# Slot rescheduling of the bank_w projections: V parts one slot earlier, their Vector tails one slot later, with a new order of work on Scalar, Vector and Tensor

A Trainium2 kernel in raw Bass, reviewed for correctness before it was run.

## The reference

~~~python
import numpy as np
import jax
import jax.numpy as jnp
def _softmax(x, axis=-1):
    return jax.nn.softmax(x, axis=axis)
def _gelu(x):
    return jax.nn.gelu(x, approximate=True)
def _silu(x):
    return jax.nn.silu(x)
def _sigmoid(x):
    return jax.nn.sigmoid(x)
def _layernorm(x, axis=-1, eps=1e-05):
    m = jnp.mean(x, axis=axis, keepdims=True)
    v = jnp.var(x, axis=axis, keepdims=True)
    return (x - m) / jnp.sqrt(v + eps)
def _scatter_add(tgt, idx, src, axis=0):
    return tgt.at[idx].add(src)
def _segment_sum(src, seg, n):
    return jax.ops.segment_sum(src, seg, n)
kernel_name = 'mk_conv_seq_d2_conv_nchw512_r4_6c5825'
def setup_inputs(seed: int=0):
    np.random.seed(seed)
    _w = jnp.asarray
    def _rec_inputs():
        import jax
        import jax.numpy as jnp
        _gk = jax.random.key(seed)
        x = -0.0003929 + 0.9999 * jax.random.normal(jax.random.fold_in(_gk, 1), (32, 128, 32, 32), jnp.float32)
        return x
    x = _rec_inputs()
    def _L0_conv_setup():
        import jax, jax.numpy as jnp
        import numpy as np
        GROUPS = 32
        EPS = 1e-05
        def _group_norm(x, w, b):
            B, C, H, W = x.shape
            xg = x.reshape(B, GROUPS, C // GROUPS, H, W)
            mean = xg.mean(axis=(2, 3, 4), keepdims=True)
            var = xg.var(axis=(2, 3, 4), keepdims=True)
            xg = (xg - mean) * jax.lax.rsqrt(var + EPS)
            return xg.reshape(B, C, H, W) * w[None, :, None, None] + b[None, :, None, None]
        key = jax.random.key(seed)
        ks = jax.random.split(key, 7)
        B, C, H, W = (32, 128, 32, 32)
        x = jax.random.normal(ks[0], (B, C, H, W), dtype=jnp.float32)
        gn_w = jnp.ones((C,), dtype=jnp.float32)
        gn_b = jnp.zeros((C,), dtype=jnp.float32)
        qkv_w = jax.random.normal(ks[1], (3 * C, C), dtype=jnp.float32) * C ** (-0.5)
        qkv_b = jax.random.normal(ks[2], (3 * C,), dtype=jnp.float32) * 0.02
        proj_w = jax.random.normal(ks[3], (C, C), dtype=jnp.float32) * C ** (-0.5)
        proj_b = jax.random.normal(ks[4], (C,), dtype=jnp.float32) * 0.02
        return {'x': x, 'gn_w': gn_w, 'gn_b': gn_b, 'qkv_w': qkv_w, 'qkv_b': qkv_b, 'proj_w': proj_w, 'proj_b': proj_b}
    _L0_conv_all = _L0_conv_setup()
    _L0_conv_in = {k: v for k, v in _L0_conv_all.items() if k in ('gn_w', 'gn_b', 'qkv_w', 'qkv_b', 'proj_w', 'proj_b')}
    del _L0_conv_all
    def _L1_conv_setup():
        import jax, jax.numpy as jnp
        import numpy as np
        B, C, H, W = (4, 128, 16, 16)
        CQK = C // 8
        key = jax.random.key(seed)
        ks = jax.random.split(key, 8)
        s = 0.05
        return {'x': jax.random.normal(ks[0], (B, C, H, W), dtype=jnp.float32), 'Wq': jax.random.normal(ks[1], (CQK, C), dtype=jnp.float32) * s, 'bq': jax.random.normal(ks[2], (CQK,), dtype=jnp.float32) * s, 'Wk': jax.random.normal(ks[3], (CQK, C), dtype=jnp.float32) * s, 'bk': jax.random.normal(ks[4], (CQK,), dtype=jnp.float32) * s, 'Wv': jax.random.normal(ks[5], (C, C), dtype=jnp.float32) * s, 'bv': jax.random.normal(ks[6], (C,), dtype=jnp.float32) * s, 'gamma': jax.random.normal(ks[7], (1,), dtype=jnp.float32)}
    _L1_conv_all = _L1_conv_setup()
    _L1_conv_in = {k: v for k, v in _L1_conv_all.items() if k in ('Wq', 'bq', 'Wk', 'bk', 'Wv', 'bv', 'gamma')}
    del _L1_conv_all
    return {'x': x, 'L0_conv_gn_w': _L0_conv_in['gn_w'], 'L0_conv_gn_b': _L0_conv_in['gn_b'], 'L0_conv_qkv_w': _L0_conv_in['qkv_w'], 'L0_conv_qkv_b': _L0_conv_in['qkv_b'], 'L0_conv_proj_w': _L0_conv_in['proj_w'], 'L0_conv_proj_b': _L0_conv_in['proj_b'], 'L1_conv_Wq': _L1_conv_in['Wq'], 'L1_conv_bq': _L1_conv_in['bq'], 'L1_conv_Wk': _L1_conv_in['Wk'], 'L1_conv_bk': _L1_conv_in['bk'], 'L1_conv_Wv': _L1_conv_in['Wv'], 'L1_conv_bv': _L1_conv_in['bv'], 'L1_conv_gamma': _L1_conv_in['gamma']}
def reference(x, L0_conv_gn_w, L0_conv_gn_b, L0_conv_qkv_w, L0_conv_qkv_b, L0_conv_proj_w, L0_conv_proj_b, L1_conv_Wq, L1_conv_bq, L1_conv_Wk, L1_conv_bk, L1_conv_Wv, L1_conv_bv, L1_conv_gamma):
    import jax
    import jax.numpy as jnp
    def _L0_conv_ref(x, gn_w, gn_b, qkv_w, qkv_b, proj_w, proj_b):
        import jax, jax.numpy as jnp
        import numpy as np
        GROUPS = 32
        EPS = 1e-05
        def _group_norm(x, w, b):
            B, C, H, W = x.shape
            xg = x.reshape(B, GROUPS, C // GROUPS, H, W)
            mean = xg.mean(axis=(2, 3, 4), keepdims=True)
            var = xg.var(axis=(2, 3, 4), keepdims=True)
            xg = (xg - mean) * jax.lax.rsqrt(var + EPS)
            return xg.reshape(B, C, H, W) * w[None, :, None, None] + b[None, :, None, None]
        B, C, H, W = x.shape
        h = _group_norm(x, gn_w, gn_b).reshape(B, C, H * W)
        qkv = jnp.einsum('oc,bcn->bon', qkv_w, h) + qkv_b[None, :, None]
        q, k, v = jnp.split(qkv, 3, axis=1)
        scale = C ** (-0.5)
        attn = jax.nn.softmax(jnp.einsum('bcn,bcm->bnm', q, k) * scale, axis=-1)
        h = jnp.einsum('bcm,bnm->bcn', v, attn)
        h = jnp.einsum('oc,bcn->bon', proj_w, h) + proj_b[None, :, None]
        return x + h.reshape(B, C, H, W)
    def _L1_conv_ref(x, Wq, bq, Wk, bk, Wv, bv, gamma):
        import jax, jax.numpy as jnp
        import numpy as np
        B, C, H, W = (4, 128, 16, 16)
        CQK = C // 8
        b, c, h, w = x.shape
        hw = h * w
        q = jnp.einsum('bchw,dc->bdhw', x, Wq) + bq[None, :, None, None]
        k = jnp.einsum('bchw,dc->bdhw', x, Wk) + bk[None, :, None, None]
        v = jnp.einsum('bchw,dc->bdhw', x, Wv) + bv[None, :, None, None]
        q = q.reshape(b, -1, hw)
        k = k.reshape(b, -1, hw)
        v = v.reshape(b, -1, hw)
        attn = jax.nn.softmax(jnp.einsum('bdi,bdj->bij', q, k), axis=-1)
        out = jnp.einsum('bcj,bij->bci', v, attn).reshape(b, c, h, w)
        return gamma[0] * out + x
    def _gn(v, G=32, eps=1e-05):
        B_, C_, H_, W_ = v.shape
        g = v.reshape(B_, G, C_ // G, H_, W_)
        m = jnp.mean(g, axis=(2, 3, 4), keepdims=True)
        s = jnp.var(g, axis=(2, 3, 4), keepdims=True)
        return ((g - m) / jnp.sqrt(s + eps)).reshape(v.shape)
    def _ln_c(v, eps=1e-06):
        m = jnp.mean(v, axis=1, keepdims=True)
        s = jnp.var(v, axis=1, keepdims=True)
        return (v - m) / jnp.sqrt(s + eps)
    def _ln_t(v, eps=1e-05):
        m = jnp.mean(v, axis=-1, keepdims=True)
        s = jnp.var(v, axis=-1, keepdims=True)
        return (v - m) / jnp.sqrt(s + eps)
    def _to_tokens(v):
        B_, C_, H_, W_ = v.shape
        return v.reshape(B_, C_, H_ * W_).transpose(0, 2, 1)
    def _from_tokens(t, like):
        B_, C_, H_, W_ = like.shape
        return t.transpose(0, 2, 1).reshape(B_, C_, H_, W_)
    x = _L0_conv_ref(x, L0_conv_gn_w, L0_conv_gn_b, L0_conv_qkv_w, L0_conv_qkv_b, L0_conv_proj_w, L0_conv_proj_b)
    x = _L1_conv_ref(x, L1_conv_Wq, L1_conv_bq, L1_conv_Wk, L1_conv_bk, L1_conv_Wv, L1_conv_bv, L1_conv_gamma)
    return x
_drawn_inputs = setup_inputs
def setup_inputs(seed=0):
    import zlib
    import numpy as np
    out = dict(_drawn_inputs(seed))
    spreads = {'L0_conv_gn_w': (1.0, 0.2), 'L0_conv_gn_b': (0.0, 0.1)}
    factors = {'L0_conv_proj_b': 2.794,
     'L1_conv_Wq': 8.0,
     'L1_conv_bq': 8.0,
     'L1_conv_Wk': 8.0,
     'L1_conv_bk': 8.0,
     'L1_conv_Wv': 8.0,
     'L1_conv_bv': 8.0}
    for name, (base, spread) in spreads.items():
        noise = np.random.default_rng([zlib.crc32(name.encode()), seed]).standard_normal(out[name].shape)
        drawn = base * np.exp(spread * noise) if base else spread * noise
        out[name] = jnp.asarray(drawn.astype(out[name].dtype))
    for name, factor in factors.items():
        out[name] = (out[name] * factor).astype(out[name].dtype)
    return out
~~~

## The kernel before

This version passed the check below.

Parts that the change does not touch are left out, as marked.

~~~python
from contextlib import ExitStack
import math
import concourse.bass as bass
from concourse import mybir
F32 = mybir.dt.float32
F16 = mybir.dt.float16
ALU = mybir.AluOpType
ACT = mybir.ActivationFunctionType
AX = mybir.AxisListType
IMAGES = 32
C = 128
N = 1024
HALF = 512
TILES = N // C
PER_HALF = TILES // 2
CQK = C // 8
GROUP = C // 32
EPS = 1e-5
W_UP = 64.0
P_UP = 4096.0
BN = 6
RING = 4
VW = C + 2
GN_STEPS = 7
ROOT_STEPS = 4
K_SIDE, Q_SIDE = 1, 0
PARTS = (K_SIDE, K_SIDE, Q_SIDE, Q_SIDE)
TURNED = (slice(0, C), slice(C, 2 * C))
X_BUFS = 3
PAIRED = 2
SWING, ATTEND, ADD = (1, 0), 3, 4
FIRST_SLOT = -16
SETUP_QK, SETUP_V, SETUP_FOLD, SETUP_QK1, SET_UP = -8, -5, (0, 1), 2, 3
BIASED = -6
def start0(n):
    return n * TILES // 2 if n < PAIRED else (n - PAIRED // 2) * TILES
def start1(n):
    early = start0(PAIRED) + 1 + n * TILES
    return early if n < IMAGES - PAIRED else start1(IMAGES - PAIRED - 1) + TILES + (n - IMAGES + PAIRED) * TILES // 2
LAST_SLOT = start1(IMAGES - 1) + TILES // 2 + ADD
class Tile:
    def __init__(self, layer, n, t, lane, slot):
        self.layer, self.n, self.t, self.lane, self.slot = layer, n, t, lane, slot
        self.p = n % 2
def tiles_of_lane(lane):
    tiles = []
    for layer, start, paired in ((0, start0, range(PAIRED)), (1, start1, range(IMAGES - PAIRED, IMAGES))):
        for n in range(IMAGES):
            for t in range(TILES):
                if n in paired and t % 2 == lane:
                    tiles.append(Tile(layer, n, t, lane, start(n) + t // 2))
                elif n not in paired and layer == lane:
                    tiles.append(Tile(layer, n, t, lane, start(n) + t))
    tiles.sort(key=lambda tile: tile.slot)
    for i, tile in enumerate(tiles):
        tile.i = i
    return tiles
LANES = [tiles_of_lane(lane) for lane in range(2)]
TILE_AT = [{tile.slot: tile for tile in tiles} for tiles in LANES]
class Steps:
    def __init__(self, *parts, first={}):
        steps = [(offset(n) if callable(offset) else start0(n) + offset, n, part)
                 for n in range(IMAGES) for part, offset in enumerate(first.get(n, parts))]
        steps.sort(key=lambda step: step[0])
        self.number = {step[1:]: i + 1 for i, step in enumerate(steps)}
        self.slots = {}
        for slot, n, part in steps:
            self.slots.setdefault(slot, []).append((Image(n), part))
    def at(self, slot):
        return self.slots.get(slot, [])
    def count(self, n, part):
        return self.number[n, part]
class Image:
    def __init__(self, n):
        self.n, self.p = n, n % 2
    def at_least(self, n):
        return self.n >= n
LOADS = Steps(-16)
LOADS_LEFT = -11
STATS = Steps(-12, -11, first={1: (-11, -11), 2: (-9, -9)})
GN = Steps(-10, -9, first={2: (-8, -7)})
ROOT, H_FULL = Steps(-8, first={1: (-9,), 2: (-6,)}), Steps(-7, first={1: (-8,), 2: (-5,)})
H_HEAD, H_TAIL = Steps(-7, first={2: (-5,)}), Steps(-6, first={1: (-7,), 2: (-4,)})
X_BIAS = Steps(-5, first={0: (2,), 1: (1,), 2: (0,), 3: (-4,)})
QK = Steps(-5, -4, -3, 0, first={0: (-5, -4, -3, 0), 1: (-4, -3, -2, -1), 2: (-4, -3, -2, 0)})
QK_SPLIT = Steps(-4, -3, -2, 1, first={0: (-5, -4, -3, 0), 1: (-3, -2, -1, 0), 2: (-3, -2, -1, 1)})
H_TAIL_FIRST = -6
V_SLOTS = {1: (-1, 0)}
QK1_SLOTS = {0: (6, 7), 1: (8, 11), IMAGES - 1: (10, 11)}
V1_SLOTS = {0: (8, 11), 1: (9, 10), IMAGES - 1: (13, 14)}
V, QK1, V1 = (0, 1), (2, 3), (4, 5)
W = Steps(1, 2, 11, 15, 12, 14,
          first={n: V_SLOTS.get(n, (1, 2)) + QK1_SLOTS.get(n, (11, 15)) + V1_SLOTS.get(n, (12, 14))
                 for n in (0, 1, IMAGES - 1)})
QK1_COPY = Steps(12, 16, first={n: tuple(slot + 1 for slot in QK1_SLOTS[n]) for n in QK1_SLOTS})
X1_BIAS = Steps(15, first={0: (9,), IMAGES - 1: (12,)})
STORE = Steps(lambda n: start1(n) + 9, lambda n: start1(n) + 13,
              first={n: (lambda n: start1(n) + 6, lambda n: start1(n) + 8)
                     for n in range(IMAGES - PAIRED, IMAGES)})
def every_slot(body, first, end=LAST_SLOT + 1):
    for slot in range(first, end):
        body(slot)
def build(nc, x, gn_w, gn_b, qkv_w, qkv_b, proj_w, proj_b, Wq, bq, Wk, bk, Wv, bv, gamma, out):
    ctx = ExitStack()
    with ctx:
        def sb(name, shape, dt=F32):
            return ctx.enter_context(nc.sbuf_tensor(name, shape, dt))
        def ps(name, shape):
            return ctx.enter_context(nc.psum_tensor(name, shape, F32))
        def sem(name):
            return ctx.enter_context(nc.semaphore(name))
        x_img = x.rearrange("b c h w -> b c (h w)")
        out_img = out.rearrange("b c h w -> b c (h w)")
        ident = sb("ident", [C, C])
        group_mean = sb("group_mean", [C, C])
        w_qkv = sb("w_qkv", [C, 3, C])
        w_proj = sb("w_proj", [C, C])
        w_vproj_t = sb("w_proj_t", [C, C])
        w_head = sb("w_head", [C, 3, C], F16)
        w_tail = sb("w_tail", [C, 3, C], F16)
        w1_qk = sb("w1_qk", [2 * CQK, C])
        w1_qk_t = sb("w1_qk_t", [C, 2, C])
        w1_v = sb("w1_v", [C, C])
        w1_v_t = sb("w1_v_t", [C, C])
        gnw = sb("gnw", [C, 1])
        gnb = sb("gnb", [C, 1])
        b_q = sb("b_q", [C, 1])
        b_k = sb("b_k", [C, 1])
        b_v = sb("b_v", [C, 1])
        b_proj = sb("b_proj", [C, 1])
        bias0 = sb("bias0", [C, 1])
        b1_qk = sb("b1_qk", [C, 2])
        b1_masked = sb("b1_masked", [C, 2])
        masks = sb("masks", [C, 2])
        mask_parts = sb("mask_parts", [C, 4])
        b1_v = sb("b1_v", [C, 1])
        gam = sb("gam", [C, 1])
        gam_bv = sb("gam_bv", [C, 1])
        x_raw = sb("x_raw", [C, X_BUFS, N])
        xb = sb("xb", [C, 2, N])
        stats = sb("stats", [C, 2, BN])
        mv = sb("mv", [C, 2])
        minus_half = sb("minus_half", [C, 1])
# ... lines 144 to 219 left out
        def qk_bank(im, j):
            if im.n == 0 and j in (1, 2):
                return scores[1][:, (j - 1) * HALF:j * HALF]
            return bank_t[:, :] if im.n else bank_w[:, :]
        def two_before(tile):
            return LANES[tile.lane][tile.i - 2] if tile.i >= 2 else None
        @block.sync
        def _(sp):
# ... lines 228 to 247 left out
            def body(slot):
                for im, _ in LOADS.at(slot):
                    load_x(im)
                if tile := TILE_AT[0].get(slot - SWING[0]):
                    swing(tile)
                for im, h in STORE.at(slot):
                    store_y(im, h)
                if tile := TILE_AT[1].get(slot - SWING[1]):
                    swing(tile)
            load_x(Image(0))
# ... lines 258 to 263 left out
            for h in range(2):
                for r in range(8):
                    src = bk if (r < 4) == (h == 0) else bq
                    sp.dma_start(b1_qk[r * CQK:(r + 1) * CQK, h:h + 1], col(src)).then_inc(b1_loaded, 16)
            every_slot(body, LOADS_LEFT)
# ... lines 269 to 271 left out
        def _(pool):
# ... lines 273 to 345 left out
            def qk_split(im, j):
                s, h = PARTS[j], j % 2
                part = (slice(None), im.p, s, slice(h * HALF, (h + 1) * HALF))
                pool.wait_ge(qk_out, QK.count(im.n, j))
                stand_apart()
                if im.n == 1 and j == 0:
                    pool.wait_ge(qk_tailed, 4)
                    stand_apart()
                nc.gpsimd.tensor_scalar(qk_head[part], qk32[:, s, h, :], 1.0, 1.0, ALU.mult,
                                        ALU.mult).then_inc(qk_headed, 1)
                pool.wait_ge(qk_headed, QK_SPLIT.count(im.n, j))
                nc.gpsimd.tensor_tensor(qk_tail[part], qk32[:, s, h, :], qk_head[part],
                                        ALU.subtract).then_inc(qk_tailed, 1)
            def body(slot):
                for im, _ in ROOT.at(slot):
                    gn_root_out(im)
                for im, _ in H_FULL.at(slot):
                    h_full(im)
                for im, _ in H_TAIL.at(slot):
                    if im.n:
                        h_tail_out(im)
                for im, _ in X1_BIAS.at(slot):
                    x1_bias(im)
                for im, _ in X_BIAS.at(slot):
                    x_bias(im)
                for im, j in QK_SPLIT.at(slot):
                    if im.n:
                        qk_split(im, j)
                if tile := TILE_AT[0].get(slot):
                    head_row0(tile)
                    tail_row0(tile)
            every_slot(body, FIRST_SLOT)
        @block.scalar
        def _(act):
# ... lines 380 to 386 left out
            def exponent1(tile):
                act.wait_ge(maxed[1], tile.i + 1)
                nc.scalar.activation(scores[1][:, :], scores[1][:, :], ACT.Exp,
                                     bias=nmax[1][:, tile.i % TILES:tile.i % TILES + 1],
                                     scale=1.0).then_inc(exped[1], 1)
            def head_row1(tile):
                if early := two_before(tile):
                    act.wait_ge(swung[1][early.i % RING], swings(early))
                act.wait_ge(exped[1], tile.i + 1)
                nc.scalar.activation(rows[1][:, tile.i % 2, 0, :], scores[1][:, :], ACT.Copy,
                                     scale=P_UP).then_inc(row_headed[1], 1)
            def norm(tile):
                l = tile.lane
                act.wait_ge(inverted[l], tile.i + 1)
                nc.scalar.activation(normal[l][:, :], mixed[l][:, 0:C], ACT.Copy,
                                     scale=rinv[l][:, tile.i % TILES:tile.i % TILES + 1]).then_inc(normed[l], 1)
            def qk_copy_out(im, j):
                s, h = PARTS[j], j % 2
                act.wait_ge(qk_made, QK.count(im.n, j))
                if im.at_least(1):
                    act.wait_ge(qk_tailed, QK_SPLIT.count(im.n - 1, j))
                bias, scale = (b_q, C ** -0.5 / W_UP) if s == Q_SIDE else (b_k, 1.0 / W_UP)
                nc.scalar.activation(qk32[:, s, h, :], qk_bank(im, j), ACT.Identity, bias=bias[:, 0:1],
                                     scale=scale).then_inc(qk_out, 1)
            def qk1_mask_out(im, h):
                act.wait_ge(w_made, W.count(im.n, QK1[h]))
                nc.scalar.activation(qk1_masked[:, :], bank_w[:, :], ACT.Identity, bias=b1_masked[:, h:h + 1],
                                     scale=masks[:, h:h + 1]).then_inc(qk1_headed, 1)
            def qk1_copy(im, h):
                act.wait_ge(w_tailed, W.count(im.n, QK1[h]))
                queries, copy = ((slice(64, 128), slice(0, 64)), (slice(0, 64), slice(64, 128)))[h]
                nc.scalar.activation(qk1[copy, im.p, 2, :], qk1[queries, im.p, h, :],
                                     ACT.Copy).then_inc(qk1_copied, 1)
            def h_head_out(im):
                act.wait_ge(gn_root, im.n * ROOT_STEPS + ROOT_STEPS)
                if im.at_least(2):
                    act.wait_ge(w_made, W.count(im.n - 2, V[1]))
                nc.scalar.activation(h_head[:, im.p, :], x_raw[:, im.n % X_BUFS, :], ACT.Identity, bias=gs[:, 5:6],
                                     scale=gs[:, 4:5]).then_inc(h_head_done, 1)
            def v_head_out(im, h):
                act.wait_ge(w_made, W.count(im.n, V[h]))
                nc.scalar.activation(v_head[:, im.p, PER_HALF * h:PER_HALF * (h + 1), 0:C],
                                     bank_w[:, :].rearrange("p (t c) -> p t c", c=C), ACT.Copy,
                                     scale=1.0 / W_UP).then_inc(v_headed, 1)
            def v1_head_out(im, h):
                act.wait_ge(w_made, W.count(im.n, V1[h]))
                nc.scalar.activation(v1_head[:, im.p, PER_HALF * h:PER_HALF * (h + 1), 0:C],
                                     bank_w[:, :].rearrange("p (t c) -> p t c", c=C),
                                     ACT.Copy).then_inc(v1_headed, 1)
            def body(slot):
                for im, h in QK1_COPY.at(slot):
                    qk1_copy(im, h)
                if tile := TILE_AT[1].get(slot):
                    exponent1(tile)
                    head_row1(tile)
                if tile := TILE_AT[0].get(slot):
                    exponent0(tile)
                for im, part in W.at(slot):
                    if part in V:
                        v_head_out(im, part - V[0])
                    elif part in QK1:
                        qk1_mask_out(im, part - QK1[0])
                    else:
                        v1_head_out(im, part - V1[0])
                for im, j in QK.at(slot):
                    qk_copy_out(im, j)
                for im, _ in H_HEAD.at(slot):
                    h_head_out(im)
                for lane in range(2):
                    if tile := TILE_AT[lane].get(slot - ATTEND):
                        norm(tile)
            act.dma_start(gnw[:, :], col(gn_w)).then_inc(gn_loaded, 16)
            act.dma_start(gnb[:, :], col(gn_b)).then_inc(gn_loaded, 16)
            for dst, src in ((b_q, col(qkv_b[0:C])), (b_k, col(qkv_b[C:2 * C])),
                             (b_v, col(qkv_b[2 * C:3 * C])), (b_proj, col(proj_b)), (b1_v, col(bv)),
                             (gam, col(gamma).partition_broadcast(C))):
                act.dma_start(dst[:, :], src).then_inc(b_loaded, 16)
            act.wait_ge(consts_made, 8)
            nc.scalar.activation(warm[:, :], minus_half[:, :], ACT.Exp)
            every_slot(body, FIRST_SLOT, BIASED)
            act.wait_ge(b_loaded, 16 * B_LOADS)
            act.wait_ge(setup_dve, DVE_B_Q)
            every_slot(body, BIASED, SET_UP)
            act.wait_ge(b1_loaded, 16 * B1_LOADS)
            act.wait_ge(setup_dve, DVE_ALL)
            every_slot(body, SET_UP)
        @block.vector
        def _(dve):
            def row_max(tile):
                l = tile.lane
                dve.wait_ge(scored[l], tile.i + 1)
                nc.vector.reduce_max(nmax[l][:, tile.i % TILES:tile.i % TILES + 1], scores[l][:, :], AX.X,
                                     negate=True).then_inc(maxed[l], 1)
            def exp_bias(tile):
                at = slice(tile.i % TILES, tile.i % TILES + 1)
                dve.wait_ge(maxed[0], tile.i + 1)
                nc.vector.tensor_scalar(ebias[:, at], nmax[0][:, at], math.log(P_UP), 1.0,
                                        ALU.add, ALU.mult).then_inc(ebiased, 1)
            def invert(tile):
                l = tile.lane
                dve.wait_ge(attended[l], tile.i + 1)
                nc.vector.reciprocal(rinv[l][:, tile.i % TILES:tile.i % TILES + 1],
                                     mixed[l][:, C:C + 1]).then_inc(inverted[l], 1)
            def tail_row1(tile):
                dve.wait_ge(row_headed[1], tile.i + 1)
                nc.vector.scalar_tensor_tensor(out=rows[1][:, tile.i % 2, 1, :], in0=scores[1][:, :], scalar=P_UP,
                                               in1=rows[1][:, tile.i % 2, 0, :], op0=ALU.mult,
                                               op1=ALU.subtract).then_inc(row_tailed[1], 1)
            def x1_out(tile):
                n, t, cols = tile.n, tile.t, slice(tile.t * C, (tile.t + 1) * C)
                if t == 0:
                    dve.wait_ge(x_biased, n + 1)
                    if n >= 2:
                        dve.wait_ge(x1_biased, n - 1)
                nc.vector.tensor_tensor(x1[:, tile.p, cols], bank_t[:, TURNED[tile.lane]], xb[:, tile.p, cols],
                                        ALU.add).then_inc(x1_done, 1)
            def y_out(tile):
                n, t, cols = tile.n, tile.t, slice(tile.t * C, (tile.t + 1) * C)
                h = t // PER_HALF
                if t == 0:
                    dve.wait_ge(x1_biased, n + 1)
                if t % PER_HALF == 0 and n >= 1:
                    dve.wait_ge(y_stored[h], n * 16)
                nc.vector.tensor_tensor(y[:, h, (t % PER_HALF) * C:(t % PER_HALF + 1) * C],
# ... lines 511 to 532 left out
            def gn_third(im):
                dve.wait_ge(gn_pe, im.n * 2 + 2)
                nc.vector.tensor_scalar(gs[:, 6:7], bank_t[:, 1:2], EPS, 1.0, ALU.add,
                                        ALU.mult).then_inc(gn_dve, 1)
            def qk1_tail_out(im, h):
                dve.wait_ge(qk1_headed, im.n * 2 + h + 1)
                nc.vector.scalar_tensor_tensor(out=qk1[:, im.p, h, :], in0=bank_w[:, :], scalar=b1_qk[:, h:h + 1],
                                               in1=qk1_masked[:, :], op0=ALU.add,
                                               op1=ALU.subtract).then_inc(w_tailed, 1)
            def v_tail_out(im, h):
                dve.wait_ge(v_headed, im.n * 2 + h + 1)
                ts = slice(PER_HALF * h, PER_HALF * (h + 1))
                nc.vector.scalar_tensor_tensor(out=v_tail[:, im.p, ts, :],
                                               in0=bank_w[:, :].rearrange("p (t c) -> p t c", c=C),
                                               scalar=1.0 / W_UP, in1=v_head[:, im.p, ts, 0:C], op0=ALU.mult,
                                               op1=ALU.subtract).then_inc(w_tailed, 1)
            def v1_tail_out(im, h):
                dve.wait_ge(v1_headed, im.n * 2 + h + 1)
                ts = slice(PER_HALF * h, PER_HALF * (h + 1))
# ... lines 552 to 558 left out
            def qk_split_first(j):
                s, h = PARTS[j], j % 2
                part = (slice(None), 0, s, slice(h * HALF, (h + 1) * HALF))
                dve.wait_ge(qk_out, j + 1)
                nc.vector.tensor_copy(qk_head[part], qk32[:, s, h, :]).then_inc(qk_headed, 1)
                dve.wait_ge(qk_headed, j + 1)
                nc.vector.tensor_tensor(qk_tail[part], qk32[:, s, h, :], qk_head[part],
                                        ALU.subtract).then_inc(qk_tailed, 1)
            def setup_qk():
# ... lines 568 to 570 left out
                    nc.vector.tensor_scalar(w_head[:, j, :], turned_w, W_UP, 1.0,
                                            ALU.mult, ALU.mult).then_inc(setup_dve, 1)
                    dve.wait_ge(setup_dve, 2 * i + 1)
                    nc.vector.scalar_tensor_tensor(out=w_tail[:, j, :], in0=turned_w, scalar=W_UP,
                                                   in1=w_head[:, j, :], op0=ALU.mult,
                                                   op1=ALU.subtract).then_inc(setup_dve, 1)
                dve.wait_ge(b_loaded, 16 * B_LOADS)
                nc.vector.tensor_scalar(b_q[:, :], b_q[:, :], C ** -0.5, 1.0, ALU.mult,
                                        ALU.mult).then_inc(setup_dve, 1)
            def setup_v():
                dve.wait_ge(setup_pe, 4)
                nc.vector.tensor_copy(w_vproj_t[:, :], mixed[1][:, 0:C]).then_inc(setup_dve, 1)
                nc.vector.tensor_scalar(w1_v_t[:, :], mixed[1][:, C:2 * C], gam[:, 0:1], 1.0, ALU.mult,
                                        ALU.mult).then_inc(setup_dve, 1)
            def setup_fold():
                dve.wait_ge(setup_pe, 7)
                nc.vector.tensor_scalar(w_head[:, 2, :], mixed[1][:, 2 * C:3 * C], W_UP, 1.0,
                                        ALU.mult, ALU.mult).then_inc(setup_dve, 1)
                dve.wait_ge(setup_dve, DVE_FOLD - 1)
                nc.vector.scalar_tensor_tensor(out=w_tail[:, 2, :], in0=mixed[1][:, 2 * C:3 * C],
                                               scalar=W_UP, in1=w_head[:, 2, :], op0=ALU.mult,
                                               op1=ALU.subtract).then_inc(setup_dve, 1)
                nc.vector.tensor_tensor(bias0[:, :], mixed[0][:, 3 * C:3 * C + 1], b_proj[:, :],
                                        ALU.add).then_inc(setup_dve, 1)
                nc.vector.tensor_tensor(gam_bv[:, :], gam[:, :], b1_v[:, :], ALU.mult).then_inc(setup_dve, 1)
            def setup_qk1():
                for h in range(2):
                    for r in range(8):
                        src = 2 * C + (CQK if (r < 4) == (h == 0) else 0)
                        done = nc.vector.tensor_copy(w1_qk_t[:, h, r * CQK:(r + 1) * CQK],
                                                     mixed[0][:, src:src + CQK])
                done.then_inc(setup_dve, 1)
                dve.wait_ge(consts_made, 8)
                low, high = ident[:, 0:64], ident[:, 64:128]
                odd = lambda v: v.rearrange("p (g e) -> p g e", e=32)[:, :, CQK:2 * CQK]
                for j, cells in enumerate((odd(low), high[:, 32:64], low[:, 32:64], odd(high))):
                    axes = AX.XY if j in (0, 3) else AX.X
                    nc.vector.tensor_reduce(mask_parts[:, j:j + 1], cells, axes, ALU.add).then_inc(setup_dve, 1)
                dve.wait_ge(setup_dve, DVE_QK1 + 4)
                for h in range(2):
                    nc.vector.tensor_tensor(masks[:, h:h + 1], mask_parts[:, 2 * h:2 * h + 1],
                                            mask_parts[:, 2 * h + 1:2 * h + 2], ALU.add).then_inc(setup_dve, 1)
                dve.wait_ge(setup_dve, DVE_QK1 + 6)
                dve.wait_ge(b1_loaded, 16 * B1_LOADS)
                for h in range(2):
                    nc.vector.tensor_tensor(b1_masked[:, h:h + 1], masks[:, h:h + 1], b1_qk[:, h:h + 1],
                                            ALU.mult).then_inc(setup_dve, 1)
            def body(slot):
                if tile := TILE_AT[1].get(slot):
                    row_max(tile)
                if tile := TILE_AT[0].get(slot):
                    row_max(tile)
                    exp_bias(tile)
                added = [lane[slot - ADD] for lane in TILE_AT if slot - ADD in lane]
                for tile in added:
                    dve.wait_ge(turned[tile.lane], tile.i + 1)
                for tile in added:
                    (x1_out, y_out)[tile.layer](tile)
                if tile := TILE_AT[1].get(slot):
                    tail_row1(tile)
                for lane in TILE_AT:
                    if tile := lane.get(slot - ATTEND):
                        invert(tile)
                for im, part in W.at(slot):
                    if part in V:
                        v_tail_out(im, part - V[0])
                    elif part in QK1:
                        qk1_tail_out(im, part - QK1[0])
                    else:
                        v1_tail_out(im, part - V1[0])
                for im, h in STATS.at(slot):
                    gn_first(im, h)
                if slot == H_TAIL_FIRST:
                    h_tail_first()
                for im, step in GN.at(slot):
                    (gn_second, gn_third)[step](im)
                for im, j in QK_SPLIT.at(slot):
                    if im.n == 0:
                        qk_split_first(j)
            every_slot(body, FIRST_SLOT, SETUP_QK)
            setup_qk()
            every_slot(body, SETUP_QK, SETUP_V)
            setup_v()
            every_slot(body, SETUP_V, SETUP_FOLD[1])
            setup_fold()
            every_slot(body, SETUP_FOLD[1], SETUP_QK1)
            setup_qk1()
            every_slot(body, SETUP_QK1)
        @block.tensor
        def _(pe):
            mm = nc.tensor.matmul
            def split_product(dst, a_head, a_tail, b_head, b_tail, start=True, stop=True):
                mm(dst, a_head, b_head, start=start, stop=False)
                mm(dst, a_head, b_tail, start=False, stop=False)
                return mm(dst, a_tail, b_head, start=False, stop=stop)
            def scores_free(tile):
                if tile.i:
                    pe.wait_ge((exped[0], row_tailed[1])[tile.lane], tile.i)
            def score0(tile, h):
                p, t, into = tile.p, tile.t, scores[tile.lane]
                if h == 0:
                    scores_free(tile)
                    if t % PER_HALF < 2:
                        pe.wait_ge(qk_tailed, max(QK_SPLIT.count(tile.n, j) for j in range(3 if t < PER_HALF else 4)))
                ns, cols = slice(t * C, (t + 1) * C), slice(h * HALF, (h + 1) * HALF)
                done = split_product(into[:, cols],
                                     qk_head[:, p, Q_SIDE, ns], qk_tail[:, p, Q_SIDE, ns],
                                     qk_head[:, p, K_SIDE, cols], qk_tail[:, p, K_SIDE, cols])
                if h == 1:
                    done.then_inc(scored[tile.lane], 1)
            def score1(tile):
                n, p, t, into = tile.n, tile.p, tile.t, scores[tile.lane]
                scores_free(tile)
                if t < 2:
                    pe.wait_ge(qk1_copied, n * 2 + 2)
                half, ns = t // PER_HALF, slice((t % PER_HALF) * C, (t % PER_HALF + 1) * C)
                for h, low in enumerate((slice(0, 64), slice(64, 128))):
                    queries = half if h != half else 2
                    done = mm(into[:, h * HALF:(h + 1) * HALF], qk1[low, p, queries, ns],
                              qk1[low, p, h, :], start=True, stop=True)
                done.then_inc(scored[tile.lane], 1)
            def attend(tile):
                l, i, p = tile.lane, tile.i, tile.p
                r = i % RING
                vh, vt = ((v_head, v_tail), (v1_head, v1_tail))[tile.layer]
                pe.wait_ge(swung[l][r], swings(tile))
                if tile.t < 2:
                    pe.wait_ge(w_tailed, W.count(tile.n, (V, V1)[tile.layer][1]))
                if i:
                    pe.wait_ge(normed[l], i)
# ... lines 701 to 707 left out
            def adds_done(slot):
                for lane in TILE_AT:
                    if tile := lane.get(slot - ADD):
                        pe.wait_ge((x1_done, y_done)[tile.layer], tile.n * TILES + tile.t + 1)
            def evicted_here(slot):
                for im, j in QK.at(slot):
                    pe.wait_ge(qk_out, QK.count(im.n, j))
                for im, step in GN.at(slot):
                    pe.wait_ge(gn_dve, im.n * GN_STEPS + 6 + step)
            def back(tile):
# ... lines 718 to 730 left out
            def qk_project(im, j):
# ... lines 732 to 735 left out
                if im.n:
                    bank_t_read()
                elif j == 3:
                    pe.wait_ge(qk_out, 1)
                made["qk"] += 1
# ... lines 741 to 768 left out
            def gn_product(im, step):
                bank_t_read()
                if step == 0:
                    if im.n == 0:
                        pe.wait_ge(consts_made, 6)
                    pe.wait_ge(gn_dve, im.n * GN_STEPS + 3)
                    src = mv[:, 0:1]
                else:
                    pe.wait_ge(gn_dve, im.n * GN_STEPS + 6)
                    src = gs[:, 2:3]
                made["gn"] = im.n * GN_STEPS + 6 + step
                mm(bank_t[:, step:step + 1], group_mean[:, :], src, start=True,
                   stop=True).then_inc(gn_pe, 1)
            def setup_turns():
                pe.wait_ge(w_qkv_loaded, 16 * 3)
                pe.wait_ge(consts_made, 8)
                for j in range(2):
                    nc.tensor.transpose(mixed[0][:, j * C:(j + 1) * C], w_qkv[:, j, :],
                                        ident[:, :]).then_inc(setup_pe, 1)
                pe.wait_ge(w_loaded, 16 * W_LOADS)
                nc.tensor.transpose(mixed[1][:, 0:C], w_proj[:, :], ident[:, :]).then_inc(setup_pe, 1)
                nc.tensor.transpose(mixed[1][:, C:2 * C], w1_v[:, :], ident[:, :]).then_inc(setup_pe, 1)
                pe.wait_ge(setup_dve, DVE_QK)
                nc.tensor.transpose(mixed[0][:, 2 * C:2 * C + 2 * CQK], w1_qk[:, :],
                                    ident[0:2 * CQK, 0:2 * CQK]).then_inc(setup_pe, 1)
            def setup_fold():
                pe.wait_ge(setup_dve, DVE_V)
                pe.wait_ge(b_loaded, 16 * B_LOADS)
                mm(mixed[1][:, 2 * C:3 * C], w_qkv[:, 2, :], w_vproj_t[:, :], start=True,
                   stop=True).then_inc(setup_pe, 1)
                mm(mixed[0][:, 3 * C:3 * C + 1], w_vproj_t[:, :], b_v[:, :], start=True,
                   stop=True).then_inc(setup_pe, 1)
            def body(slot):
                here = [lane.get(slot - ATTEND) for lane in TILE_AT]
                for tile in here:
                    if tile:
                        attend(tile)
                for im, part in W.at(slot):
                    if part in V:
                        v_project(im, part - V[0])
                    elif part in QK1:
                        qk1_project(im, part - QK1[0])
                    else:
                        v1_project(im, part - V1[0])
                adds_done(slot)
                for im, j in QK.at(slot):
                    qk_project(im, j)
                for im, step in GN.at(slot):
                    gn_product(im, step)
                first, second = (lane.get(slot + 1) for lane in TILE_AT)
                if first and first.layer == 0:
                    score0(first, 0)
                elif first:
                    score1(first)
                if second and second.layer == 1:
                    score1(second)
                elif second:
                    score0(second, 0)
                    score0(second, 1)
                if first and first.layer == 0:
                    score0(first, 1)
                if any(here):
                    evicted_here(slot)
                for tile in here:
                    if tile:
                        back(tile)
            every_slot(body, FIRST_SLOT, SETUP_QK)
            setup_turns()
            every_slot(body, SETUP_QK, SETUP_FOLD[0])
            setup_fold()
            every_slot(body, SETUP_FOLD[0], SET_UP)
            pe.wait_ge(setup_dve, DVE_ALL)
            every_slot(body, SET_UP)
_INS = ['x', 'L0_conv_gn_w', 'L0_conv_gn_b', 'L0_conv_qkv_w', 'L0_conv_qkv_b', 'L0_conv_proj_w',
        'L0_conv_proj_b', 'L1_conv_Wq', 'L1_conv_bq', 'L1_conv_Wk', 'L1_conv_bk', 'L1_conv_Wv',
        'L1_conv_bv', 'L1_conv_gamma']
def kernel(**inputs):
    import numpy as _np
    import concourse.bacc as _bacc
    from concourse import mybir as _mybir
    from concourse.bass_utils import run_bass_kernel_spmd as _run
    nc = _bacc.Bacc("TRN2", target_bir_lowering=False, num_devices=1)
    arrays, args = {}, []
    for name in _INS:
        a = _np.ascontiguousarray(inputs[name])
        arrays[f"in_{name}_dram"] = a
        args.append(nc.dram_tensor(f"in_{name}_dram", a.shape, _mybir.dt.from_np(a.dtype), kind="ExternalInput").ap())
    out = nc.dram_tensor("out_dram", inputs['x'].shape, _mybir.dt.float32, kind="ExternalOutput").ap()
    build(nc, *args, out)
    r = _run(nc, [arrays], core_ids=[0])
    return r.results[0]["out_dram"]
~~~

## The change

The change shortens the critical path of each slot in the two-layer attention pipeline. V projections move one slot earlier, and the Vector engine takes each `bank_w` tail in the following slot, between its two row maxima, so that it no longer waits late in a slot for Scalar's head. Scalar runs the exponents first, then the QK1 copy and the norms, and only then the evictions. The Tensor engine issues lane 1's scores before lane 0's, in the order in which Vector and Scalar consume them.

~~~diff
--- before.py
+++ after.py
@@ -81,17 +81,17 @@
 GN = Steps(-10, -9, first={2: (-8, -7)})
 ROOT, H_FULL = Steps(-8, first={1: (-9,), 2: (-6,)}), Steps(-7, first={1: (-8,), 2: (-5,)})
 H_HEAD, H_TAIL = Steps(-7, first={2: (-5,)}), Steps(-6, first={1: (-7,), 2: (-4,)})
 X_BIAS = Steps(-5, first={0: (2,), 1: (1,), 2: (0,), 3: (-4,)})
-QK = Steps(-5, -4, -3, 0, first={0: (-5, -4, -3, 0), 1: (-4, -3, -2, -1), 2: (-4, -3, -2, 0)})
-QK_SPLIT = Steps(-4, -3, -2, 1, first={0: (-5, -4, -3, 0), 1: (-3, -2, -1, 0), 2: (-3, -2, -1, 1)})
+QK = Steps(-5, -4, -3, 0, first={0: (-5, -4, -3, -1), 1: (-4, -3, -2, -1), 2: (-4, -3, -2, 0)})
+QK_SPLIT = Steps(-4, -3, -2, 1, first={0: (-5, -4, -3, -1), 1: (-3, -2, -1, 0), 2: (-3, -2, -1, 1)})
 H_TAIL_FIRST = -6
-V_SLOTS = {1: (-1, 0)}
+V_SLOTS = {0: (1, 2), 1: (-1, 0)}
 QK1_SLOTS = {0: (6, 7), 1: (8, 11), IMAGES - 1: (10, 11)}
 V1_SLOTS = {0: (8, 11), 1: (9, 10), IMAGES - 1: (13, 14)}
 V, QK1, V1 = (0, 1), (2, 3), (4, 5)
-W = Steps(1, 2, 11, 15, 12, 14,
-          first={n: V_SLOTS.get(n, (1, 2)) + QK1_SLOTS.get(n, (11, 15)) + V1_SLOTS.get(n, (12, 14))
+W = Steps(0, 1, 11, 15, 12, 14,
+          first={n: V_SLOTS.get(n, (0, 1)) + QK1_SLOTS.get(n, (11, 15)) + V1_SLOTS.get(n, (12, 14))
                  for n in (0, 1, IMAGES - 1)})
 QK1_COPY = Steps(12, 16, first={n: tuple(slot + 1 for slot in QK1_SLOTS[n]) for n in QK1_SLOTS})
 X1_BIAS = Steps(15, first={0: (9,), IMAGES - 1: (12,)})
 STORE = Steps(lambda n: start1(n) + 9, lambda n: start1(n) + 13,
@@ -433,15 +433,18 @@
                 nc.scalar.activation(v1_head[:, im.p, PER_HALF * h:PER_HALF * (h + 1), 0:C],
                                      bank_w[:, :].rearrange("p (t c) -> p t c", c=C),
                                      ACT.Copy).then_inc(v1_headed, 1)
             def body(slot):
-                for im, h in QK1_COPY.at(slot):
-                    qk1_copy(im, h)
                 if tile := TILE_AT[1].get(slot):
                     exponent1(tile)
                     head_row1(tile)
                 if tile := TILE_AT[0].get(slot):
                     exponent0(tile)
+                for im, h in QK1_COPY.at(slot):
+                    qk1_copy(im, h)
+                for lane in range(2):
+                    if tile := TILE_AT[lane].get(slot - ATTEND):
+                        norm(tile)
                 for im, part in W.at(slot):
                     if part in V:
                         v_head_out(im, part - V[0])
                     elif part in QK1:
@@ -451,11 +454,8 @@
                 for im, j in QK.at(slot):
                     qk_copy_out(im, j)
                 for im, _ in H_HEAD.at(slot):
                     h_head_out(im)
-                for lane in range(2):
-                    if tile := TILE_AT[lane].get(slot - ATTEND):
-                        norm(tile)
             act.dma_start(gnw[:, :], col(gn_w)).then_inc(gn_loaded, 16)
             act.dma_start(gnb[:, :], col(gn_b)).then_inc(gn_loaded, 16)
             for dst, src in ((b_q, col(qkv_b[0:C])), (b_k, col(qkv_b[C:2 * C])),
                              (b_v, col(qkv_b[2 * C:3 * C])), (b_proj, col(proj_b)), (b1_v, col(bv)),
@@ -617,8 +617,15 @@
                                             ALU.mult).then_inc(setup_dve, 1)
             def body(slot):
                 if tile := TILE_AT[1].get(slot):
                     row_max(tile)
+                for im, part in W.at(slot - 1):
+                    if part in V:
+                        v_tail_out(im, part - V[0])
+                    elif part in QK1:
+                        qk1_tail_out(im, part - QK1[0])
+                    else:
+                        v1_tail_out(im, part - V1[0])
                 if tile := TILE_AT[0].get(slot):
                     row_max(tile)
                     exp_bias(tile)
                 added = [lane[slot - ADD] for lane in TILE_AT if slot - ADD in lane]
@@ -630,15 +637,8 @@
                     tail_row1(tile)
                 for lane in TILE_AT:
                     if tile := lane.get(slot - ATTEND):
                         invert(tile)
-                for im, part in W.at(slot):
-                    if part in V:
-                        v_tail_out(im, part - V[0])
-                    elif part in QK1:
-                        qk1_tail_out(im, part - QK1[0])
-                    else:
-                        v1_tail_out(im, part - V1[0])
                 for im, h in STATS.at(slot):
                     gn_first(im, h)
                 if slot == H_TAIL_FIRST:
                     h_tail_first()
@@ -815,19 +815,15 @@
                     qk_project(im, j)
                 for im, step in GN.at(slot):
                     gn_product(im, step)
                 first, second = (lane.get(slot + 1) for lane in TILE_AT)
-                if first and first.layer == 0:
-                    score0(first, 0)
-                elif first:
-                    score1(first)
-                if second and second.layer == 1:
-                    score1(second)
-                elif second:
-                    score0(second, 0)
-                    score0(second, 1)
-                if first and first.layer == 0:
-                    score0(first, 1)
+                for tile in (second, first):
+                    if tile and tile.layer == 1:
+                        score1(tile)
+                for tile in (second, first):
+                    if tile and tile.layer == 0:
+                        score0(tile, 0)
+                        score0(tile, 1)
                 if any(here):
                     evicted_here(slot)
                 for tile in here:
                     if tile:
~~~

## The check

The check is the build for the chip, then a run in the instruction-level simulator with its race detector on. The run must end, and the outputs must be finite and agree with the reference within bounds. The ways it can end:

A. it passes
B. a data race: two accesses to the same memory (SBUF, PSUM or DRAM) that nothing orders, a PSUM bank conflict among them
C. a semaphore race: a wait that different increments can meet, or an increment or clear that is not ordered with a wait and can change what the wait sees
D. deadlock or hang: instructions wait on each other for ever, whether the build finds the cycle, the simulator stops, or the run times out
E. NaN or inf turns up in an output or on the way
F. wrong values: finite, but they differ from the reference by more than the check allows
G. a read of memory that was never written or still holds another tile's data, or an access out of bounds
H. the build refuses the kernel: no space, an operand or instruction that the hardware rules do not allow, or a check of the builder such as low-precision accumulation
I. the chip stops the program with an error

## The review, before the run

**Slot tables with numbers.** `start0` gives 0, 4, 8, 16, … and `start1(0)` is 9. The new `W` slots are:
- Image 0: V 1, 2; QK1 6, 7; V1 8, 11.
- Image 1: V 3, 4; QK1 12, 15; V1 13, 14.
- Image 2 uses the default tuple: V 8, 9; QK1 19, 23; V1 20, 22.
- In steady state, modulo 8: V 0, 1; QK1 3, 7; V1 4, 6, with no collision.
- Image 31: V 240, 241; QK1 250, 251; V1 253, 254, which collide with nothing.

Slot 8 now holds two parts: image 0's first V1 half (number 7 in `W`) and image 2's first V half (number 8). Before the change image 2's V stood at 9 and 10, so no slot held two parts.

**bank_w at slot 8 (least trusted).** Both parts use the one `bank_w`, since `v1_head_out` and `v_head_out` both read `bank_w[:, :]`. The Tensor engine may write part 8 only after part 7's tail has read the bank, so it needs `w_tailed >= 7`. The project functions are left out of the listing. The earlier version passed while reusing this bank for every part, so such a wait must exist.

Part 7's tail now runs in Vector's `body(9)`, from `for im, part in W.at(slot - 1)`. Ahead of it stands `if tile := TILE_AT[1].get(slot): row_max(tile)`. Lane 1 has a tile at slot 9: layer 1, image 0, t = 0, with i = 8. That `row_max` waits for `scored[1] >= 9`.

The Tensor engine issues that tile's `score1` in `body(8)`, after the whole `W.at(slot)` loop. The cycle is:
- Tensor, in `body(8)`, waits for `w_tailed` 7 before its second projection.
- Vector, in `body(9)`, waits for `scored[1]` 9 before the tail that gives `w_tailed` 7.
- `scored[1]` 9 comes later in the Tensor engine's own `body(8)`.

Scalar does not break the cycle. It can finish `v1_head_out(0, 0)`, then stops in `v_head_out(2, 0)` on `w_made` 8. With the old Vector loop the tail ran in the same slot, so two parts in one slot would have drained. The collision and the delay together make the cycle.

**Consecutive-slot parts.** For V at s and s+1, the tail of s waits for lane 1's scores of slot s+1, which were issued in Tensor's `body(s)`. This is safe, and it covers 1→2, 3→4, 6→7 and 7→8.

**QK1 copy.** `act.wait_ge(w_tailed, …)` is met in Vector's same slot, after `row_max` of lane 1. The exponents now come first on Scalar and need scores from the previous Tensor slot. Safe.

**Attend.** Image 0's last V tail runs in Vector's `body(3)`, and the first attend is in Tensor's `body(3)`. Lane 1's scores for slot 3 were issued in `body(2)`. Safe.

**Norm moved up.** It needs `inverted`, which needs this slot's attend and `tail_row1`. `head_row1` is already issued on Scalar. `evicted_here` waits for `qk_out`, which follows norm without a cycle.

**Image 0's QK part 3 at -1.** The `QK` and `QK_SPLIT` numbers stay 1 to 4. Its V starts at slot 1, after the folded weights. Safe.

**Score order.** Each lane keeps its own `scores_free` wait, and Vector and Scalar also take lane 1 first. Safe.

**Buffers.** `qk1_masked` is rewritten only after the next `w_made`, which follows the earlier tail. `v_head` parity reuse comes after the attends of image n-2. `h_head` reuse waits for V[1], which still follows QK part 3 in Tensor order.

**Numerics and operands.** The arithmetic, shapes and dtypes are unchanged. The last `W` slot is 254 and the loop ends at 261, so no tail is dropped.

If the hidden wait were weaker than inferred, the same spot would be a race on `bank_w`.

A 3%, B 4%, C 1%, D 89%, E 0.5%, F 1%, G 0.5%, H 0.5%, I 0.5%

Forecast: D

## The result

The version deadlocked.

~~~text
DeadlockException: Deadlock detected!
simulate(): machine quiescent with 35 timeline(s) still parked — deadlock:
  core 0 I-10373: parked on SemWait { wait: SyncWait { sync_type: semaphore, id: 137, ant_name: Some("scored1"), wait_mode: sem_ge_imm, wait_value: Some(9), wait_reg: None }, receive_overhead_ns: 7 }
  core 0 I-10375: parked on DeviceAcquire { device: Engine { engine: DVE, component: WAIT_STAGE }, role: OTHER, parts: DeviceParts { mask: 65535, mode: 0 } }
  core 0 I-10377: parked on DeviceAcquire { device: Engine { engine: DVE, component: WAIT_STAGE }, role: OTHER, parts: DeviceParts { mask: 65535, mode: 0 } }
  core 0 I-10379: parked on DeviceAcquire { device: Engine { engine: DVE, component: WAIT_STAGE }, role: OTHER, parts: DeviceParts { mask: 65535, mode: 0 } }
  core 0 I-10381: parked on DeviceAcquire { device: Engine { engine: DVE, component: WAIT_STAGE }, role: OTHER, parts: DeviceParts { mask: 65535, mode: 0 } }
  core 0 I-10383: parked on DeviceAcquire { device: Engine { engine: DVE, component: WAIT_STAGE }, role: OTHER, parts: DeviceParts { mask: 65535, mode: 0 } }
  core 0 I-156: parked on SemWait { wait: SyncWait { sync_type: semaphore, id: 152, ant_name: Some("row_tailed1"), wait_mode: sem_ge_imm, wait_value: Some(9), wait_reg: None }, receive_overhead_ns: 0 }
  core 0 I-15953: parked on DeviceAcquire { device: Engine { engine: PE, component: WAIT_STAGE }, role: OTHER, parts: DeviceParts { mask: 65535, mode: 0 } }
  core 0 I-15953: parked on SemWait { wait: SyncWait { sync_type: semaphore, id: 129, ant_name: Some("w_tailed"), wait_mode: sem_ge_imm, wait_value: Some(7), wait_reg: None }, receive_overhead_ns: 29 }
  core 0 I-15954: parked on DeviceAcquire { device: Engine { engine: PE, component: WAIT_STAGE }, role: OTHER, parts: DeviceParts { mask: 65535, mode: 0 } }
  core 0 I-15955: parked on DeviceAcquire { device: Engine { engine: PE, component: WAIT_STAGE }, role: OTHER, parts: DeviceParts { mask: 65535, mode: 0 } }
  core 0 I-15956: parked on DeviceAcquire { device: Engine { engine: PE, component: WAIT_STAGE }, role: OTHER, parts: DeviceParts { mask: 65535, mode: 0 } }
  core 0 I-15957: parked on DeviceAcquire { device: Engine { engine: PE, component: WAIT_STAGE }, role: OTHER, parts: DeviceParts { mask: 65535, mode: 0 } }
  core 0 I-15958: parked on DeviceAcquire { device: Engine { engine: PE, component: WAIT_STAGE }, role: OTHER, parts: DeviceParts { mask: 65535, mode: 0 } }
  core 0 I-15959: parked on DeviceAcquire { device: Engine { engine: PE, component: WAIT_STAGE }, role: OTHER, parts: DeviceParts { mask: 65535, mode: 0 } }
[cut]
~~~

## The repair

A later version passed the same check. Against the failing version:

~~~diff
--- before.py
+++ after.py
@@ -81,19 +81,19 @@
 GN = Steps(-10, -9, first={2: (-8, -7)})
 ROOT, H_FULL = Steps(-8, first={1: (-9,), 2: (-6,)}), Steps(-7, first={1: (-8,), 2: (-5,)})
 H_HEAD, H_TAIL = Steps(-7, first={2: (-5,)}), Steps(-6, first={1: (-7,), 2: (-4,)})
 X_BIAS = Steps(-5, first={0: (2,), 1: (1,), 2: (0,), 3: (-4,)})
 QK = Steps(-5, -4, -3, 0, first={0: (-5, -4, -3, -1), 1: (-4, -3, -2, -1), 2: (-4, -3, -2, 0)})
 QK_SPLIT = Steps(-4, -3, -2, 1, first={0: (-5, -4, -3, -1), 1: (-3, -2, -1, 0), 2: (-3, -2, -1, 1)})
 H_TAIL_FIRST = -6
 V_SLOTS = {0: (1, 2), 1: (-1, 0)}
 QK1_SLOTS = {0: (6, 7), 1: (8, 11), IMAGES - 1: (10, 11)}
-V1_SLOTS = {0: (8, 11), 1: (9, 10), IMAGES - 1: (13, 14)}
+V1_SLOTS = {0: (10, 11), 1: (9, 10), IMAGES - 1: (13, 14)}
 V, QK1, V1 = (0, 1), (2, 3), (4, 5)
 W = Steps(0, 1, 11, 15, 12, 14,
           first={n: V_SLOTS.get(n, (0, 1)) + QK1_SLOTS.get(n, (11, 15)) + V1_SLOTS.get(n, (12, 14))
                  for n in (0, 1, IMAGES - 1)})
 QK1_COPY = Steps(12, 16, first={n: tuple(slot + 1 for slot in QK1_SLOTS[n]) for n in QK1_SLOTS})
 X1_BIAS = Steps(15, first={0: (9,), IMAGES - 1: (12,)})
 STORE = Steps(lambda n: start1(n) + 9, lambda n: start1(n) + 13,
               first={n: (lambda n: start1(n) + 6, lambda n: start1(n) + 8)
                      for n in range(IMAGES - PAIRED, IMAGES)})
~~~

## Why

**Two parts in one slot.** The `W` table gives each of its `bank_w` jobs a slot (image 0's QK parts 0 and 3 also use `bank_w`, from the `QK` table, before slot 0). `start0(2)` is 8, and the new default `W = Steps(0, 1, 11, 15, 12, 14,` puts image 2's V halves at 8 and 9. They stood at 9 and 10 before.

Image 0 keeps `V1_SLOTS = {0: (8, 11), ...`, so its first V1 half is also at slot 8. Sorted, the slots run 1, 2, 3, 4, 6, 7, 8, 8, and so on. Image 0's V1 half is number 7 and image 2's V half is number 8.

**Code order on the two engines.**
- Tensor, `body(8)`: attends, then `for im, part in W.at(slot):` with part 7 and then part 8. Only after that loop does it take `lane.get(slot + 1)` and issue `score1` for lane 1's tile at slot 9.
- Vector, `body(9)`: first `if tile := TILE_AT[1].get(slot):` with `row_max(tile)`. Then comes `for im, part in W.at(slot - 1):`, which holds the tail of part 7.

Lane 1 carries eight layer-0 tiles at slots 0 to 7: the odd tiles of images 0 and 1. `start1(0)` is 9, so the tile at slot 9 has i = 8, and its `row_max` waits for `scored[1]` to reach 9.

**The cycle.** Both parts use `bank_w`, so Tensor must have part 7's tail before it writes part 8. The tool shows this wait: `w_tailed` with `wait_value: Some(7)`, beside entries for the PE wait stage. Its line is left out of the listing, but no printed wait on `w_tailed` works out to 7.

That tail stands behind `row_max` in Vector's `body(9)`. The tool shows that wait as well: `scored1` with `wait_value: Some(9)`, with later Vector instructions behind it. The ninth `scored1` increment stands behind part 8 in Tensor's `body(8)`. Neither engine can go on.

Both edits are needed. With the old Vector loop the tails of slot 8 ran in `body(8)`, before the wait on the ninth score, so two parts would have drained (by reading, not run). With one part per slot in these tables, any lane-1 `row_max` ahead of a tail that Tensor waits for has scores that Tensor has already issued.

**The repair.** Its single changed line is `V1_SLOTS = {0: (10, 11), 1: (9, 10), IMAGES - 1: (13, 14)}`. Slots 8 and 9 now hold image 2's V, slots 10 and 11 hold image 0's V1, and slot 12 starts image 1's QK1. No slot holds two parts anywhere in the table.

Layer 1's first attend of image 0 is in slot 12, and V1's last tail is in Vector's `body(12)`, whose scores were issued in Tensor's `body(11)`. The repaired version passed the same check.

This cures the deadlock for these tables. The ordering hazard remains: another collision followed by a lane-1 tile would hang again. Running the tails ahead of lane 1's `row_max` should also break this cycle; not run.

**Unrelated.** The repair keeps Scalar's new order, Tensor's lane-1-first scores and QK part 3 at -1, and it passes.

**Not settled.** The engine behind the wait on `row_tailed1` 9 is not named. That increment comes from `tail_row1` of the same tile, later in Vector's `body(9)`, so the wait is a consequence of the cycle. The rest of the parked list is cut.

## On a chip

A chip would hang as well: the two waits need each other, and neither engine reaches its increment. The Trainium skill's "Debugging Trainium Hangs" page names an unsatisfiable set of semaphore waits as a cause of hangs, and its "PSUM — Partial Sum Buffer" page says that matmuls start and complete in program order, so the later scores cannot overtake the blocked projection. No chip run is shown.

## The review in hindsight

The review was right, and the tool's two values are the ones it derived: `w_tailed` 7 and `scored[1]` 9. The deciding step was to turn the relative slot tables into absolute slots and numbers, which showed that slot 8 "now holds two parts". It then put `row_max` ahead of the delayed tail in Vector's `body(9)`, and `score1` behind the `W` loop in Tensor's `body(8)`.

The wait for part 7's tail was inferred, because the project functions are left out. The review said so and named the race that would follow if the wait were weaker. The tool message confirms the wait.

Its remark that the cycle needs both the collision and the delay agrees with the repair, which removes only the collision and passes.

## What to carry to other kernels

When jobs that share one buffer are moved in a slot table, write out the absolute slots of every special-cased image beside the default ones and look for two jobs in one slot. When the release of a buffer is moved to a later trip, list the waits that now stand ahead of it and check that the engine waiting for the release has already issued what those waits need. A steady state without collisions does not clear the prologue: here the hang lay where image 0's own table met image 2's default.
